# A change to a kernel

A Trainium2 kernel in raw Bass. Each change is traced through the code before it is run; then its result is given, and at the end why.

## The inputs

From the reference program:

~~~python
kernel_name = 'mk_prb_d1_jaxref_r8_5d4ddb'
_drawn_inputs = setup_inputs
def setup_inputs(seed: int=0):
    np.random.seed(seed)
    _w = jnp.asarray
    def _L0_attn_setup():
        import jax, jax.numpy as jnp
        import numpy as np
        B, S, D = (2, 256, 128)
        H, DH = (16, 64)
        SCALE = DH ** (-0.5)
        key = jax.random.key(seed)
        ks = jax.random.split(key, 5)
        def w(k, shape):
            return jax.random.normal(k, shape, dtype=jnp.float32) * 0.02
        return {'x': jax.random.normal(ks[0], (B, S, D), dtype=jnp.float32), 'Wq': w(ks[1], (D, H * DH)), 'Wk': w(ks[2], (D, H * DH)), 'Wv': w(ks[3], (D, H * DH)), 'Wo': w(ks[4], (H * DH, D)), 'bo': jnp.zeros((D,), dtype=jnp.float32)}
    _L0_attn_in = _L0_attn_setup()
    def _L0_ffn_setup():
        import jax, jax.numpy as jnp
        import numpy as np
        B, T, D, E = (4, 128, 128, 8)
        HD = 4 * D
        key = jax.random.key(seed)
        k1, k2, k3, k4 = jax.random.split(key, 4)
        std = 0.5 * D ** (-0.5)
        bound = 3.0 ** 0.5 * std
        x = jax.random.normal(k1, (B, T, D), dtype=jnp.float32)
        router_w = jax.random.normal(k2, (E, D), dtype=jnp.float32) * 0.02
        expert_fc = jax.random.uniform(k3, (E, D, HD), dtype=jnp.float32, minval=-bound, maxval=bound)
        expert_proj = jax.random.normal(k4, (E, D, HD), dtype=jnp.float32) * 0.02
        return {'x': x, 'router_w': router_w, 'expert_fc': expert_fc, 'expert_proj': expert_proj}
    _L0_ffn_in = _L0_ffn_setup()
    _d = {'L0_attn_x': _L0_attn_in['x'], 'L0_attn_Wq': _L0_attn_in['Wq'], 'L0_attn_Wk': _L0_attn_in['Wk'], 'L0_attn_Wv': _L0_attn_in['Wv'], 'L0_attn_Wo': _L0_attn_in['Wo'], 'L0_attn_bo': _L0_attn_in['bo'], 'L0_ffn_router_w': _L0_ffn_in['router_w'], 'L0_ffn_expert_fc': _L0_ffn_in['expert_fc'], 'L0_ffn_expert_proj': _L0_ffn_in['expert_proj']}
    _x0 = _d['L0_attn_x']
    _d['L0_attn_x'] = jax.random.normal(jax.random.fold_in(jax.random.key(seed), 1), (1, 2048, 128), dtype=_x0.dtype)
    del _x0
    return _d
def setup_inputs(seed=0):
    import zlib
    import numpy as np
    out = dict(_drawn_inputs(seed))
    spreads = {'L0_attn_bo': (0.0, 0.316)}
    factors = {'L0_attn_Wq': 8.0, 'L0_attn_Wk': 8.0, 'L0_attn_Wv': 8.0, 'L0_attn_Wo': 8.0}
    for name, (base, spread) in spreads.items():
        noise = np.random.default_rng([zlib.crc32(name.encode()), seed]).standard_normal(out[name].shape)
        drawn = base * np.exp(spread * noise) if base else spread * noise
        out[name] = jnp.asarray(drawn.astype(out[name].dtype))
    for name, factor in factors.items():
        out[name] = (out[name] * factor).astype(out[name].dtype)
    return out
~~~

## The kernel

This version passes the check below. Parts that the changes do not touch are left out, as marked.

~~~python
from contextlib import ExitStack
import numpy as np
import concourse.bass as bass
from concourse import mybir
F32 = mybir.dt.float32
F32R = mybir.dt.float32r
U32 = mybir.dt.uint32
I32 = mybir.dt.int32
ALU = mybir.AluOpType
ACT = mybir.ActivationFunctionType
AX = mybir.AxisListType
S, D, H, DH = 2048, 128, 16, 64
E, HD = 8, 512
P = 128
NT = S // P
QB = 512
JB = S // QB
TB = QB // P
PAIRS = H // 2
NB = PAIRS * JB
NC = HD // P
SCALE = DH ** -0.5
EPS = 1e-5
class Lin:
    def __init__(self, off, coef=0, i=None):
        self.off, self.coef, self.i = off, (coef if i is not None else 0), i
    def __add__(self, k):
        return Lin(self.off + k, self.coef, self.i)
    def __sub__(self, k):
        return self + (-k)
    def __floordiv__(self, k):
        assert self.coef % k == 0
        return Lin(self.off // k, self.coef // k, self.i)
    def __mod__(self, k):
        assert self.coef % k == 0
        return self.off % k
    def place(self, a, r=0):
        v = a * self.off + r
        return v if self.i is None else self.i * (a * self.coef) + v
    def times(self, a, r=0):
        assert self.i is None or a * self.off + r >= 1
        return self.place(a, r)
def wait(eng, sem, value):
    if isinstance(value, int) and value <= 0:
        return
    eng.wait_ge(sem, value)
def address(eng, value):
    return value if isinstance(value, int) else eng.snap(value)
LEAD = 8
UNITS = 2 * TB * JB
SLOTS = 6
BATCH = 4
AT_DEN, AT_KV, AT_Q, AT_WO, AT_NM, AT_T = 4, (1, 9), 7, 11, 11, 12
AT_INV, AT_ON = (4, 8), 9
AT_TOK, AT_UP, AT_DOWN = 2, 3, 6
TILES = NT + E - 1
TILE0 = 3
AT_Q2, AT_RANK = 2, 3
AT_PLACE, AT_OWN = (4, 8, 12), (1, 12)
SORT = [(0, kt) for kt in range(13, NT)] + [(1, kt) for kt in range(1, 14)]
FETCH = [(n, kt) for n in (NB - 4, NB - 3) for kt in (2, 5, 8, 11, 14)] + [(NB - 2, kt) for kt in range(2, 13, 2)]
BACK = (1, 2, 3, 5)
assert FETCH[0][0] >= TILE0 + TILES and len(SORT) == len(FETCH) == NT
def layer(nc, x, wq, wk, wv, wo, bo, router_wT, fc, projT, out):
    with ExitStack() as ctx:
        def sb(name, shape, dt=F32):
            return ctx.enter_context(nc.sbuf_tensor(name, shape, dt))
        def sem(name):
            return ctx.enter_context(nc.semaphore(name))
        def bank(name, n=1):
            return ctx.enter_context(nc.psum_tensor(name, [P, n * QB], F32))
        Y = sb("Y", [P, NT, D])
        xT, xhi, xlo = sb("xT", [P, S]), sb("xhi", [P, S], F32R), sb("xlo", [P, S], F32R)
        ident, ones = sb("ident", [P, P]), sb("ones", [P, P])
        own = [slice(0, DH), slice(DH, P)]
        other = [slice(DH, P), slice(0, DH)]
        maxrow = [slice(DH, DH + 1), slice(0, 1)]
        K1, K2 = ([[sb(f"{n}_{k}{h}", [P, S], F32R) for h in range(2)] for k in range(2)] for n in ("K1", "K2"))
        Q1, Q2 = ([[sb(f"{n}_{k}{h}", [P, QB], F32R) for h in range(2)] for k in range(JB)] for n in ("Q1", "Q2"))
        V = [sb(f"V{k}", [P, NT, P]) for k in range(2)]
        qhi, qlo, khi, klo = (sb(n, [P, QB], F32R) for n in ("qhi", "qlo", "khi", "klo"))
        wraw = [sb(f"wraw{k}", [P, 3, P]) for k in range(2)]
        whi = [sb(f"whi{k}", [P, 2, P], F32R) for k in range(2)]
        wlo = [sb(f"wlo{k}", [P, 2, P], F32R) for k in range(2)]
        wo_s = [sb(f"wo{k}", [P, D]) for k in range(2)]
        EX = [[sb(f"ex{h}{k}", [P, QB]) for k in range(SLOTS)] for h in range(2)]
        acc = [[sb(f"acc{h}{k}", [P, QB]) for k in range(2)] for h in range(2)]
        xn = V[1]
        back = xT[:, :].rearrange("p (t d) -> p t d", d=D)
        halves, mean_var = sb("halves", [P, NT, 6]), sb("mean_var", [P, NT, 2])
        std, rstd = sb("std", [P, NT]), sb("rstd", [P, NT])
        bob, eps = sb("bob", [P, D]), sb("eps", [P, 1])
# ... lines 93 to 106 left out
        sorted_x = nc.dram_tensor("sorted_x", (TILES * P, D), F32, kind="Internal").ap()
        sorted_y = nc.dram_tensor("sorted_y", (TILES * P, D), F32, kind="Internal").ap()
        osb, rd = sb("osb", [P, QB]), sb("rd", [P, QB])
        on = osb
        mx, nm = sb("mx", [P, 2, UNITS]), sb("nm", [P, 2, 2 * TB])
        mrow = sb("mrow", [2 * TB, P], F32R)
        MB = [bank(f"MB{k}") for k in range(3)]
        SB = [bank(f"SB{k}") for k in range(3)]
        OB, XB = bank("OB"), bank("XB")
        t_s, t_m, t_pv, t_q, t_k, t_v, t_den, t_wo, t_nm = (
            sem(f"t_{n}") for n in ("s", "m", "pv", "q", "k", "v", "den", "wo", "nm"))
        a_e, a_o, a_q, a_k, a_w, a_v, a_nm, a_den = (
            [sem("a_e0"), sem("a_e1")], *(sem(f"a_{n}") for n in ("o", "q", "k", "w", "v", "nm", "den")))
        v_m, v_nm, v_q, v_k, v_w, v_rd, v_y = (
            sem(f"v_{n}") for n in ("m", "nm", "q", "k", "w", "rd", "y"))
        sums = [[sem(f"sum{h}_{k}") for k in range(2)] for h in range(2)]
        g_on, g_c = sem("g_on"), sem("g_c")
        d_x, d_c = [sem(f"d_x{j}") for j in range(JB)], sem("d_c")
        v_half, v_mv, a_std, v_rs, v_xn, t_x, a_x, g_lo, g_y, g_i, g_z = (sem(n_) for n_ in (
            "v_half", "v_mv", "a_std", "v_rs", "v_xn", "t_x", "a_x", "g_lo", "g_y", "g_i", "g_z"))
        a_q0 = sem("a_q0")
        t_lg, t_rk, v_r, v_mask, v_slot, v_own, d_sort = (
            sem(n_) for n_ in ("t_lg", "t_rk", "v_r", "v_mask", "v_slot", "v_own", "d_sort"))
        d_tile, t_tok, t_up, t_down, a_tok, a_up, a_res, g_hid, d_res, d_back, v_back = (
            sem(n_) for n_ in ("d_tile", "t_tok", "t_up", "t_down", "a_tok", "a_up", "a_res", "g_hid", "d_res",
                               "d_back", "v_back"))
        d_q, d_nm = ([sem(f"d_{n}{k}") for k in range(JB)] for n in ("q", "nm"))
        d_k, d_w, d_wo = ([sem(f"d_{n}{k}") for k in range(2)] for n in ("k", "w", "wo"))
        d_k0 = [sem(f"d_k0{c}") for c in range(JB)]
        d_q0 = sem("d_q0_")
        v_on = sem("v_on")
        d_out = sem("d_out")
        QD, KD = 6 * 16, 6 * 16
        def unit(n, kt, h):
            g = UNITS + 2 * kt + h + LEAD
            return n + g // UNITS, g % UNITS
        def in_ring(i):
            return i if i < 2 else (i + 1) % 3
        def ring_before(n, i):
            return (n - 1, {0: 29, 1: 30, 4: 31}[i]) if i in (0, 1, 4) else (n, i - (2 if i < 4 else 3))
        def on_pool(n, kt):
            return kt % BATCH == 1 or (kt % BATCH == 2 and n.off != 1)
        def ex_slot(kt):
            return SLOTS - 1 if kt == NT - 1 else kt % (SLOTS - 1)
        def slot_before(n, kt):
            if kt == NT - 1:
                return n - 1, kt
            return (n, kt - SLOTS + 1) if kt >= SLOTS - 1 else (n - 1, kt + NT - SLOTS)
        def added(n, kt):
            return (n // 2).times(NT - 1, max(kt, 1))
        def kv_jobs(n):
            j = n % JB
            return [("k" if j < 2 else "v", n // JB + 1, 2 * (j % 2) + c) for c in range(2)]
        def q_jobs(n, kt):
            if n.i is None and n.off == 0:
                return [Lin(2)] * (kt == AT_Q2) + [Lin(3)] * (kt == AT_WO)
            return [n + 3] * (kt == AT_Q and before(n, NB - 3))
        def schedule(eng, first, block, last):
            first()
            block(Lin(0))
            for n in range(1, NB):
                block(Lin(n))
            last()
        def before(n, limit):
            return n.i is not None or n.off < limit
        def q_ready(eng, m):
            wait(eng, d_q[m % JB], (m // JB).times(QD, QD))
        BETWEEN = {3: ("v", 0), 7: ("v", 1), 11: ("v", 2), 15: ("v", 3), 19: ("q", 1),
                   21: ("r", 0), 23: ("r", 1), 25: ("r", 2), 27: ("r", 3)}
        START = [SB[0], SB[1], OB, XB]
        TX = [MB[0], MB[1], MB[2], SB[2]]
        ORDER = [r * JB + c for c in range(JB) for r in range(2 * TB)]
        LAST = [SB[0], SB[1], MB[0], MB[1]]
        def k_ready(eng, pair):
            wait(eng, d_k[pair % 2], (pair // 2).times(JB * KD, JB * KD))
        def chunk(a, j):
            return a[:, j * TB:(j + 1) * TB, :]
        def over(a, n):
            return a.unsqueeze(2).to_broadcast([P, a.shape[1], n])
        def under(a, n):
            return a.unsqueeze(1).to_broadcast([P, n, a.shape[1]])
        def has_tile(n):
            return TILE0 <= n.off < TILE0 + TILES
        with nc.Block() as block:
            @block.sync
            def _(sp):
                def load_w(pair):
                    k, cols = pair % 2, bass.ds(address(sp, pair.place(P)), P)
                    wait(sp, t_v, pair.times(JB, -JB))
                    for n, w in enumerate((wq, wk, wv)):
                        sp.dma_start(wraw[k][:, n, :], w[:, cols]).then_inc(d_w[k], 16)
                def load_wo(pair):
                    rows = bass.ds(address(sp, pair.place(P)), P)
                    if pair.i is not None or pair.off:
                        wait(sp, t_wo, pair.times(JB, 1 - JB))
                    sp.dma_start(wo_s[pair % 2][:, :], wo[rows, :]).then_inc(d_wo[pair % 2], 16)
                def copy(dst, src, s):
                    sp.dma_start(dst.bitcast(F32), src.bitcast(F32)).then_inc(s, 16)
                def spread_q(m):
                    k = m % JB
                    wait(sp, v_q, m.times(1, 1))
                    for h in range(2):
                        copy(Q1[k][h][own[h], :], qhi[own[h], :], d_q[k])
                        copy(Q2[k][h][own[h], :], qhi[own[h], :], d_q[k])
                        copy(Q1[k][h][other[h], :], qlo[own[h], :], d_q[k])
                def spread_k(pair, c):
                    k, q = pair % 2, slice(c * QB, (c + 1) * QB)
                    wait(sp, v_k, pair.times(JB, c + 1))
                    for h in range(2):
                        copy(K1[k][h][own[h], q], khi[own[h], :], d_k[k])
                        copy(K1[k][h][other[h], q], khi[own[h], :], d_k[k])
                        copy(K2[k][h][own[h], q], klo[own[h], :], d_k[k])
                def spread_k0(c):
                    q = slice(c * QB, (c + 1) * QB)
                    sp.wait_ge(a_k, c + 1)
                    for h in range(2):
                        copy(K1[0][h][other[h], q], K1[0][h][own[h], q], d_k0[c])
                def spread_q0():
                    sp.wait_ge(v_q, 1)
                    for h in range(2):
                        copy(Q1[0][h][other[h], :], qlo[own[h], :], d_q0)
                def place_max(m):
                    k = m % JB
                    wait(sp, a_nm, m.times(1, 1))
                    wait(sp, g_c, 1)
                    for h in range(2):
                        copy(Q2[k][h][maxrow[h], :], mrow[h * TB:(h + 1) * TB, :], d_nm[k])
                def load_tile(r):
                    e = sp.value_load(owner_i[0:1, bass.ds(r.place(1), 1)], min_val=0, max_val=E - 1)
                    sp.dma_start(tok[:, :], sorted_x[bass.ds(r.place(P), P), :]).then_inc(d_tile, 16)
                    sp.dma_start(w1[:, :], fc[bass.ds(e, 1), :, :].rearrange("e d h -> d (e h)")).then_inc(d_tile, 16)
                    sp.dma_start(w2[:, :, :], projT[bass.ds(e, 1), :, :].rearrange("e (c p) d -> p (e c) d", p=P))\
                      .then_inc(d_tile, 16)
                def store_tile(r):
                    wait(sp, a_res, r.times(1, 1))
                    sp.dma_start(sorted_y[bass.ds(r.place(P), P), :], res[:, :]).then_inc(d_res, 16)
# ... lines 243 to 291 left out
                def last():
                    ov = out.rearrange("o (t p) d -> p (o t) d", p=P)
                    for j in range(JB - 1):
                        sp.wait_ge(v_y, NB - JB + j + 1)
                        sp.wait_ge(v_back, j + 1)
                        sp.dma_start(chunk(ov, j), chunk(Y, j)).then_inc(d_out, 16)
                    for q in range(TB):
                        k = NT - TB + q
                        sp.wait_ge(v_y, NB + q)
                        sp.dma_start(ov[:, k:k + 1, :], Y[:, k:k + 1, :]).then_inc(d_out, 16)
                    sp.wait_ge(d_out, 16 * (JB - 1 + TB))
                schedule(sp, first, one, last)
            @block.gpsimd
            def _(pool):
                def add(n, kt, h):
                    a, done = acc[h][n % 2], sums[h][n % 2]
                    wait(pool, a_e[h], n.times(NT, kt + 1))
                    if kt == 1:
                        src = EX[h][0]
                    else:
                        wait(pool, done, added(n, kt - 1))
                        src = a
                    pool.tensor_tensor(a[:, :], src[:, :], EX[h][ex_slot(kt)][:, :], ALU.add).then_inc(done, 1)
                def normalise(n):
                    wait(pool, v_rd, n.times(2, 2))
                    wait(pool, a_o, n.times(1, 1))
                    pool.tensor_tensor(on[:, :], osb[:, :], rd[:, :], ALU.mult).then_inc(g_on, 1)
                def square(r):
                    wait(pool, a_up, r.times(1, 1))
                    pool.tensor_tensor(hid[:, :], up[:, :], up[:, :], ALU.mult).then_inc(g_hid, 1)
                def indexed(k):
                    return bass.IndirectOffsetOnAxis(ap=slot[:, k:k + 1], axis=0)
                def low_x(j):
                    q = slice(j * QB, (j + 1) * QB)
                    pool.wait_ge(a_x, j + 1)
                    pool.tensor_tensor(xlo[:, q], xT[:, q], xhi[:, q], ALU.subtract).then_inc(g_lo, 1)
                def sort_tokens(ks):
                    pool.wait_ge(v_slot, 1)
                    pool.wait_ge(d_res, 16)
                    for k in ks:
                        pool.indirect_dma_start(sorted_x, indexed(k), xn[:, k, :], None).then_inc(d_sort, 16)
                def fetch_results(ks):
                    pool.wait_ge(d_res, 16 * (TILES + 1))
                    pool.wait_ge(t_v, NB)
                    for k in ks:
                        pool.indirect_dma_start(back[:, k, :], None, sorted_y, indexed(k)).then_inc(d_back, 16)
                def first():
# ... lines 339 to 342 left out
                    pool.affine_select(out=ident[:, :], in_=ident[:, :], compare_op=ALU.not_equal, fill=1.0,
                                       base=0, pattern=[[-1, P]], channel_multiplier=1).then_inc(g_i, 1)
                    pool.memset(ones[:, :], 1.0).then_inc(g_i, 1)
                    pool.wait_ge(g_i, 5)
                    pool.affine_select(out=before_p[:, :], in_=ones[:, :], compare_op=ALU.is_gt, fill=0.0,
# ... lines 348 to 372 left out
                    for j in range(JB):
                        pool.wait_ge(v_xn, j + 1)
                        pool.tensor_tensor(chunk(Y, j), chunk(Y, j), under(bob[:, :], TB), ALU.add).then_inc(g_y, 1)
                def one(n):
                    for kt in range(1, NT):
# ... lines 378 to 390 left out
            def _(act):
                def exps(n, kt):
                    for h in range(2):
                        wait(act, t_s, n.times(2 * NT, 2 * kt + h + 1))
                        old = slot_before(n, kt)
                        if old[0].i is not None or old[0].off >= 0:
                            wait(act, t_pv, old[0].times(NT, old[1] + 1))
                            wait(act, sums[h][old[0] % 2], added(*old))
                        act.activation(EX[h][ex_slot(kt)][:, :], SB[in_ring(2 * kt + h)][:, :], ACT.Exp).then_inc(a_e[h], 1)
                def split_w(pair):
                    k = pair % 2
                    wait(act, d_w[k], (pair // 2).times(48, 48))
                    wait(act, t_q, pair.times(JB, -JB))
                    act.activation(whi[k][:, :, :], wraw[k][:, 0:2, :], ACT.Copy).then_inc(a_w, 1)
                def high_q(m):
                    wait(act, t_q, m.times(1, 1))
                    q_ready(act, m - 1)
                    act.activation(qhi[:, :], XB[:, :], ACT.Copy, scale=SCALE).then_inc(a_q, 1)
# ... lines 409 to 423 left out
                def max_rows(m):
                    wait(act, t_nm, m.times(1, 1))
                    if not (m.i is None and m.off == 0):
                        old = m - 1
                        wait(act, d_nm[old % JB], (old // JB).times(32, 32))
                    act.activation(mrow[:, :], XB[0:2 * TB, 0:P], ACT.Copy).then_inc(a_nm, 1)
                def take_o(n):
                    wait(act, t_pv, n.times(NT, NT))
                    act.activation(osb[:, :], OB[:, :], ACT.Copy).then_inc(a_o, 1)
                def take_sums(n):
                    wait(act, t_den, n.times(1, 1))
                    act.activation(rd[:, :], XB[:, :], ACT.Copy).then_inc(a_den, 1)
                def root(j):
                    c = slice(j * TB, (j + 1) * TB)
                    act.wait_ge(v_mv, j + 1)
                    act.activation(std[:, c], mean_var[:, c, 1:2].rearrange("p t o -> p (t o)"), ACT.Sqrt,
                                   bias=eps[:, 0:1]).then_inc(a_std, 1)
                def turned(j):
                    q = slice(j * QB, (j + 1) * QB)
                    act.wait_ge(t_x, j + 1)
                    act.activation(xhi[:, q], TX[j][:, :], ACT.Copy)
                    act.activation(xT[:, q], TX[j][:, :], ACT.Copy).then_inc(a_x, 1)
                def high_k0(c):
                    act.wait_ge(t_k, c + 1)
                    for h in range(2):
                        ins = act.activation(K1[0][h][own[h], c * QB:(c + 1) * QB], START[c][own[h], :], ACT.Copy)
                    ins.then_inc(a_k, 1)
                def high_q0():
                    act.wait_ge(t_q, 1)
                    for h in range(2):
                        ins = act.activation(Q1[0][h][own[h], :], SB[0][own[h], :], ACT.Copy, scale=SCALE)
                    ins.then_inc(a_q, 1)
                def copy_q0():
                    act.wait_ge(a_q, 1)
                    for h in range(2):
                        ins = act.activation(Q2[0][h][own[h], :], Q1[0][h][own[h], :], ACT.Copy)
                    ins.then_inc(a_q0, 1)
                def copy_tokens(r):
                    wait(act, t_tok, r.times(1, 1))
                    act.activation(tokT[:, :], XB[:, 0:P], ACT.Copy).then_inc(a_tok, 1)
                def rectify(r):
                    wait(act, t_up, r.times(1, 1))
                    act.activation(up[:, :], XB[:, :], ACT.Relu).then_inc(a_up, 1)
                def take_result(r):
                    wait(act, t_down, r.times(1, 1))
                    wait(act, d_res, r.times(16, 16))
                    act.activation(res[:, :], XB[:, 0:D], ACT.Copy).then_inc(a_res, 1)
# ... lines 471 to 520 left out
            def _(dve):
                def maxima(m, i, u=None):
                    u = i if u is None else u
                    wait(dve, t_m, m.times(UNITS, i + 1))
                    dve.tensor_reduce(mx[:, m % 2, u:u + 1], MB[in_ring(i)][:, :], AX.X, ALU.max).then_inc(v_m, 1)
                def minus_max(m):
                    wait(dve, v_m, m.times(UNITS, UNITS))
                    wait(dve, t_nm, m.times(1, -1))
                    dve.tensor_reduce(nm[:, m % 2, :], mx[:, m % 2, :].rearrange("p (a b) -> p a b", b=JB), AX.X,
                                      ALU.max, negate=True).then_inc(v_nm, 1)
                def add(n, kt):
                    a = acc[0][n % 2]
                    wait(dve, a_e[0], n.times(NT, kt + 1))
                    if kt == 1:
                        src = EX[0][0]
                    else:
                        wait(dve, sums[0][n % 2], added(n, kt - 1))
                        src = a
                    dve.tensor_tensor(a[:, :], src[:, :], EX[0][ex_slot(kt)][:, :], ALU.add).then_inc(sums[0][n % 2], 1)
                def add_own(n, kt):
                    for t in range(max(kt - BATCH + 1, 1), kt + 1):
                        if not on_pool(n, t):
                            add(n, t)
                    if kt == 0 and before(n - 1, NB) and not (n.i is None and n.off == 0):
                        for t in range(NT - BATCH + 1, NT):
                            if not on_pool(n - 1, t):
                                add(n - 1, t)
                def low_w(pair):
                    k = pair % 2
                    wait(dve, a_w, pair.times(1, 1))
                    dve.tensor_tensor(wlo[k][:, :, :], wraw[k][:, 0:2, :], whi[k][:, :, :], ALU.subtract).then_inc(v_w, 1)
                def statistics(j):
                    tiles = range(j * TB, (j + 1) * TB)
                    dve.wait_ge(d_x[j], 16)
                    for k in tiles:
                        ins = dve.bn_stats(halves[:, k, :], Y[:, k, :])
                    ins.then_inc(v_half, 1)
                    dve.wait_ge(v_half, j + 1)
                    for k in tiles:
                        ins = dve.bn_aggr(mean_var[:, k, :], halves[:, k, :])
                    ins.then_inc(v_mv, 1)
                def rows(j):
                    c = slice(j * TB, (j + 1) * TB)
                    dve.wait_ge(a_std, j + 1)
                    dve.reciprocal(rstd[:, c], std[:, c]).then_inc(v_rs, 1)
                    dve.wait_ge(v_rs, j + 1)
                    for k in range(j * TB, (j + 1) * TB):
                        ins = dve.tensor_scalar(xn[:, k, :], Y[:, k, :], mean_var[:, k, 0:1], rstd[:, k:k + 1],
                                                ALU.subtract, ALU.mult)
                    ins.then_inc(v_xn, 1)
                def low_k0(c):
                    q = slice(c * QB, (c + 1) * QB)
                    dve.wait_ge(a_k, c + 1)
                    for h in range(2):
                        ins = dve.tensor_tensor(K2[0][h][own[h], q], START[c][own[h], :], K1[0][h][own[h], q], ALU.subtract)
                    ins.then_inc(v_k, 1)
                def low_q0():
                    dve.wait_ge(a_q, 1)
                    for h in range(2):
                        ins = dve.scalar_tensor_tensor(out=qlo[own[h], :], in0=SB[0][own[h], :], scalar=SCALE,
                                                       in1=Q1[0][h][own[h], :], op0=ALU.mult, op1=ALU.subtract)
                    ins.then_inc(v_q, 1)
                routed = [0]
                def step(ins):
                    routed[0] += 1
                    ins.then_inc(v_r, 1)
                    dve.wait_ge(v_r, routed[0])
                def choose():
                    logit = XB[:, 0:NT * E].rearrange("p (t e) -> p e t", e=E)
                    by_tile = logit.rearrange("p e t -> p t e")
                    dve.wait_ge(t_lg, 1)
                    dve.wait_ge(g_i, 6)
                    step(dve.tensor_reduce(top[:, :], by_tile, AX.X, ALU.max))
                    step(dve.tensor_tensor(pick[:, :, :], logit, under(top[:, :], E), ALU.is_equal))
                    step(dve.tensor_tensor(pick[:, :, :], pick[:, :, :], over(falling[:, :], NT), ALU.mult))
                    step(dve.tensor_reduce(top[:, :], pick[:, :, :].rearrange("p e t -> p t e"), AX.X, ALU.max))
                    dve.tensor_tensor(mask[:, :, :], pick[:, :, :], under(top[:, :], E), ALU.is_equal).then_inc(v_mask, 1)
                def rank(part):
                    if part == 0:
                        count_tokens()
                    elif part == 1:
                        first_tiles()
                    else:
                        find_slots()
                def count_tokens():
                    earlier = XB[:, 0:NT * E].rearrange("p (e t) -> p e t", e=E)
                    dve.wait_ge(t_rk, 1)
                    step(dve.tensor_copy(total[:, :, :].rearrange("p e t -> p (e t)"), XB[:, NT * E:2 * NT * E]))
                    dve.tensor_copy(place[:, :, :], earlier).then_inc(v_mask, 1)
                    step(dve.tensor_tensor_scan(cum[:, :, :].rearrange("p e t -> p (e t)"),
                                                gate[:, :, :].rearrange("p e t -> p (e t)"),
                                                total[:, :, :].rearrange("p e t -> p (e t)"), 0.0, ALU.mult, ALU.add))
                    dve.wait_ge(v_mask, 2)
                    step(dve.tensor_tensor(place[:, :, :], place[:, :, :], cum[:, :, :], ALU.add))
                    step(dve.tensor_tensor(place[:, :, :], place[:, :, :], total[:, :, :], ALU.subtract))
                def first_tiles():
                    step(dve.tensor_tensor(total[:, :, :], cum[:, :, NT - 1:NT].to_broadcast([P, E, NT]),
                                           under(tokens_in[:, :], E), ALU.is_gt))
                    step(dve.tensor_reduce(tiles_of[:, :], total[:, :, :], AX.X, ALU.add))
                    step(dve.tensor_tensor_scan(end[:, :], one_e[:, :], tiles_of[:, :], 0.0, ALU.mult, ALU.add))
                    step(dve.tensor_tensor(first_tile[:, :], end[:, :], tiles_of[:, :], ALU.subtract))
                    step(dve.scalar_tensor_tensor(out=place[:, :, :], in0=over(first_tile[:, :], NT), scalar=float(P),
                                                  in1=place[:, :, :], op0=ALU.mult, op1=ALU.add))
                def find_slots():
                    step(dve.tensor_tensor(place[:, :, :], place[:, :, :], mask[:, :, :], ALU.mult))
                    step(dve.tensor_reduce(top[:, :], place[:, :, :].rearrange("p e t -> p t e"), AX.X, ALU.add))
                    dve.tensor_copy(slot[:, :], top[:, :]).then_inc(v_slot, 1)
                def find_owners():
                    step(dve.tensor_tensor(past[:, :, :], over(tile_no[:, :], E), under(end[:, :], TILES), ALU.is_ge))
                    step(dve.tensor_reduce(owner[:, :], past[:, :, :], AX.X, ALU.add))
                    dve.tensor_scalar(owner_i[:, :], owner[:, :], float(E - 1), None, ALU.min).then_inc(v_own, 1)
                def take_back(j):
                    dve.wait_ge(d_back, 16 * NT)
                    dve.wait_ge(v_y, NB - 2)
                    dve.tensor_tensor(chunk(Y, j), chunk(Y, j), chunk(back, j), ALU.add).then_inc(v_back, 1)
                def low_q(m):
                    wait(dve, a_q, m.times(1, 1))
                    dve.scalar_tensor_tensor(out=qlo[:, :], in0=XB[:, :], scalar=SCALE, in1=qhi[:, :],
                                             op0=ALU.mult, op1=ALU.subtract).then_inc(v_q, 1)
                def low_k(pair, c):
                    wait(dve, a_k, pair.times(JB, c + 1))
                    dve.tensor_tensor(klo[:, :], XB[:, :], khi[:, :], ALU.subtract).then_inc(v_k, 1)
                def invert(n, part):
                    cols = slice(part * QB // 2, (part + 1) * QB // 2)
                    wait(dve, a_den, n.times(1, 1))
                    dve.reciprocal(rd[:, cols], rd[:, cols]).then_inc(v_rd, 1)
                def sum_up(n):
                    wait(dve, t_wo, n.times(1, 1))
                    if n.off == NB - 2:
                        dve.wait_ge(v_back, JB)
                    y = Y[:, (n % JB) * TB:(n % JB + 1) * TB, :].rearrange("p t d -> p (t d)")
                    dve.tensor_tensor(y, XB[:, :], y, ALU.add).then_inc(v_y, 1)
                def first():
                    statistics(0)
                    statistics(1)
                    for s_ in range(1, JB + 3):
# ... lines 657 to 666 left out
                        if s_ == 3:
                            low_q0()
                    for u in range(UNITS):
                        maxima(Lin(0), u, ORDER[u])
                        if u in BETWEEN:
                            kind, c = BETWEEN[u]
                            if kind == "q":
                                low_q(Lin(c))
                            elif kind == "r" and c == JB - 1:
                                choose()
                    minus_max(Lin(0))
                    for u in range(LEAD):
                        maxima(Lin(1), u)
                def one(n):
                    start = n.i is None and n.off == 0
                    for kt in range(NT):
                        for h in range(2):
                            m, u = unit(n, kt, h)
                            if before(m, NB):
                                maxima(m, u)
                        if kt == AT_NM and before(n, NB - 1):
                            minus_max(n + 1)
                        if kt in AT_KV and before(n, NB - JB):
                            kind, pair, c = kv_jobs(n)[AT_KV.index(kt)]
                            if kind == "k":
                                low_k(pair, c)
                        for m in q_jobs(n, kt):
                            low_q(m)
                        if kt == 0 and n % JB == 0 and before(n, NB - JB):
                            low_w(n // JB + 1)
                        if kt % BATCH == 0:
                            add_own(n, kt)
                        if kt in AT_INV and not start:
                            invert(n - 1, AT_INV.index(kt))
                        if start and kt in AT_PLACE:
                            rank(AT_PLACE.index(kt))
                        if (n.off, kt) == AT_OWN:
                            find_owners()
                        if n.off == NB - 1 and kt in BACK:
                            take_back(BACK.index(kt))
                        if kt == AT_WO:
                            if start:
                                dve.wait_ge(g_y, JB)
                            else:
                                sum_up(n - 1)
                def last():
                    def cols(q):
                        return slice(q * P, (q + 1) * P)
                    def invert_tile(q):
                        dve.reciprocal(rd[:, cols(q)], XB[:, cols(q)]).then_inc(v_rd, 1)
                    def normalise_tile(q):
                        dve.wait_ge(v_rd, 2 * (NB - 1) + q + 1)
                        dve.wait_ge(a_o, NB)
                        dve.tensor_tensor(on[:, cols(q)], osb[:, cols(q)], rd[:, cols(q)], ALU.mult).then_inc(v_on, 1)
                    def sum_tile(q):
                        y = Y[:, NT - TB + q, :]
                        dve.wait_ge(v_back, JB)
                        dve.wait_ge(t_wo, NB + q)
                        dve.tensor_tensor(y, LAST[q][:, 0:P], y, ALU.add).then_inc(v_y, 1)
                    for t in range(NT - BATCH + 1, NT):
                        if not on_pool(Lin(NB - 1), t):
                            add(Lin(NB - 1), t)
                    dve.wait_ge(t_den, NB)
                    for q in range(TB + 2):
                        if q < TB:
                            invert_tile(q)
                        if 1 <= q < TB + 1:
                            normalise_tile(q - 1)
                        if q >= 2:
                            sum_tile(q - 2)
                schedule(dve, first, one, last)
            @block.tensor
            def _(pe):
                freed = [None]
                def take_spare(sem_, value):
                    if freed[0]:
                        wait(pe, *freed[0])
                    freed[0] = (sem_, value)
                def turn_x(j):
                    pe.wait_ge(v_xn, j + 1)
                    for k in range(TB):
                        mm = pe.transpose(TX[j][:, k * P:(k + 1) * P], xn[:, j * TB + k, :], ident[:, :])
                    mm.then_inc(t_x, 1)
                def logits(j):
                    if j == 0:
                        take_spare(v_mask, 1)
                        pe.wait_ge(d_c, 32)
                    for k in range(j * TB, (j + 1) * TB):
                        mm = pe.matmul(XB[:, k * E:(k + 1) * E], xT[:, k * P:(k + 1) * P], rw[:, :], start=True, stop=True)
                    if j == JB - 1:
                        mm.then_inc(t_lg, 1)
                def ranks():
                    take_spare(v_mask, 2)
                    pe.wait_ge(g_i, 6)
                    pe.wait_ge(v_mask, 1)
                    chosen = mask[:, :, :].rearrange("p e t -> p (e t)")
                    pe.matmul(XB[:, 0:NT * E], before_p[:, :], chosen, start=True, stop=True)
                    pe.matmul(XB[:, NT * E:2 * NT * E], ones[:, :], chosen, start=True, stop=True).then_inc(t_rk, 1)
                def turn_tokens(r):
                    take_spare(a_tok, r.times(1, 1))
                    wait(pe, d_tile, r.times(48, 48))
                    pe.transpose(XB[:, 0:P], tok[:, :], ident[:, :]).then_inc(t_tok, 1)
                def expert_up(r):
                    take_spare(a_up, r.times(1, 1))
                    wait(pe, a_tok, r.times(1, 1))
                    for c in range(NC):
                        mm = pe.matmul(XB[:, c * P:(c + 1) * P], w1[:, c * P:(c + 1) * P], tokT[:, :], start=True, stop=True)
                    mm.then_inc(t_up, 1)
                def expert_down(r):
                    take_spare(a_res, r.times(1, 1))
                    wait(pe, g_hid, r.times(1, 1))
                    for c in range(NC):
                        mm = pe.matmul(XB[:, 0:D], hid[:, c * P:(c + 1) * P], w2[:, c, :], start=(c == 0), stop=(c == NC - 1))
                    mm.then_inc(t_down, 1)
                def scores(n, kt, h):
                    par, k, keys = (n // JB) % 2, n % JB, slice(kt * P, (kt + 1) * P)
                    tile = SB[in_ring(2 * kt + h)]
                    m, i = ring_before(n, 2 * kt + h)
                    wait(pe, a_e[i % 2], m.times(NT, i // 2 + 1))
                    if kt == 0 and h == 0:
                        q_ready(pe, n)
                    pe.matmul(tile[:, :], K1[par][h][:, keys], Q1[k][h][:, :], start=True, stop=False)
                    if kt == 0 and h == 0:
                        wait(pe, d_nm[k], (n // JB).times(32, 32))
                        wait(pe, g_c, 1)
                    pe.matmul(tile[:, :], K2[par][h][:, keys], Q2[k][h][:, :], start=False, stop=True).then_inc(t_s, 1)
                def max_unit(m, i, u=None):
                    u = i if u is None else u
                    h, q, c = u // (TB * JB), u // JB % TB, u % JB
                    par, k = (m // JB) % 2, m % JB
                    m0, i0 = ring_before(m, i)
                    wait(pe, v_m, m0.times(UNITS, i0 + 1))
                    if i == 0 and (m.i is not None or m.off):
                        q_ready(pe, m)
                        k_ready(pe, m // JB)
                    pe.matmul(MB[in_ring(i)][:, :], Q1[k][h][:, q * P:(q + 1) * P],
                              K1[par][h][:, c * QB:(c + 1) * QB], start=True, stop=True).then_inc(t_m, 1)
                def times_v(n, kt, tiles):
                    for h in range(2):
                        wait(pe, a_e[h], n.times(NT, kt + tiles))
                    if kt == 0:
                        wait(pe, a_o, n.times(1))
                        wait(pe, a_v, (n // JB).times(JB, JB))
                    for k in range(kt, kt + tiles):
                        for h in (0, 1) if (k - kt) % 2 == 0 else (1, 0):
                            mm = pe.matmul(OB[own[h], :], V[(n // JB) % 2][:, k, own[h]], EX[h][ex_slot(k)][:, :],
                                           start=(k == 0), stop=(k == NT - 1))
                    mm.then_inc(t_pv, tiles)
                def split_product(w, par, c, XB):
                    q = slice(c * QB, (c + 1) * QB)
                    pe.matmul(XB[:, :], whi[par][:, w, :], xhi[:, q], start=True, stop=False)
                    pe.matmul(XB[:, :], wlo[par][:, w, :], xhi[:, q], start=False, stop=False)
                    return pe.matmul(XB[:, :], whi[par][:, w, :], xlo[:, q], start=False, stop=True)
                def make_q(m, bank=XB):
                    if bank is XB:
                        take_spare(v_q, m.times(1, 1))
                    wait(pe, v_w, (m // JB).times(1, 1))
                    split_product(0, (m // JB) % 2, m % JB, bank).then_inc(t_q, 1)
                def make_kv(kind, pair, c, bank=XB):
# ... lines 826 to 830 left out
                    else:
                        take_spare(a_v, pair.times(JB, c + 1))
                        wait(pe, d_w[pair % 2], (pair // 2).times(48, 48))
                        for k in range(TB):
                            tok = slice((c * TB + k) * P, (c * TB + k + 1) * P)
                            mm = pe.matmul(XB[:, k * P:(k + 1) * P], xT[:, tok], wraw[pair % 2][:, 2, :],
                                           start=True, stop=True)
                        mm.then_inc(t_v, 1)
                def denominators(n):
                    take_spare(a_den, n.times(1, 1))
                    for h in range(2):
                        wait(pe, sums[h][n % 2], added(n, NT - 1))
                    for h in range(2):
                        mm = pe.matmul(XB[own[h], :], ones[:, 0:DH], acc[h][n % 2][:, :], start=True, stop=True)
                    mm.then_inc(t_den, 1)
                def project(n):
                    take_spare(v_y, n.times(1, 1))
                    pair = n // JB
                    wait(pe, g_on, n.times(1, 1))
                    wait(pe, d_wo[pair % 2], (pair // 2).times(16, 16))
                    for q in range(TB):
                        mm = pe.matmul(XB[:, q * P:(q + 1) * P], on[:, q * P:(q + 1) * P], wo_s[pair % 2][:, :],
                                       start=True, stop=True)
                    mm.then_inc(t_wo, 1)
                def turn_max(m):
                    take_spare(a_nm, m.times(1, 1))
                    wait(pe, v_nm, m.times(1, 1))
                    pe.transpose(XB[0:2 * TB, 0:P], nm[:, m % 2, :], ident[:, :]).then_inc(t_nm, 1)
                def first():
                    pe.wait_ge(g_i, 4)
                    for j in range(JB + 1):
                        if j < JB:
                            turn_x(j)
                        if j == 3:
                            pe.wait_ge(v_k, 1)
                            make_q(Lin(0), SB[0])
                        if j:
                            pe.wait_ge(g_lo, j)
                            make_kv("k", Lin(0), j - 1, START[j - 1])
                    pe.wait_ge(a_x, JB)
                    pe.wait_ge(d_q0, 32)
                    for u in range(UNITS):
                        if u % (2 * TB) == 0:
                            pe.wait_ge(d_k0[u // (2 * TB)], 32)
                        max_unit(Lin(0), u, ORDER[u])
                        if u in BETWEEN:
                            kind, c = BETWEEN[u]
                            if kind == "v":
                                make_kv("v", Lin(0), c)
                            elif kind == "q":
                                make_q(Lin(c))
                            else:
                                logits(c)
                    turn_max(Lin(0))
                    for u in range(LEAD):
                        max_unit(Lin(1), u)
                def one(n):
                    start = n.i is None and n.off == 0
                    for kt in range(NT):
# ... lines 890 to 892 left out
                            if before(m, NB):
                                max_unit(m, u)
                        if start and kt == AT_RANK:
                            ranks()
                        if has_tile(n):
                            if kt == AT_TOK:
                                turn_tokens(n - TILE0)
                            if kt == AT_UP:
                                expert_up(n - TILE0)
                            if kt == AT_DOWN:
                                expert_down(n - TILE0)
                        if kt in AT_KV and before(n, NB - JB):
                            make_kv(*kv_jobs(n)[AT_KV.index(kt)])
                        for m in q_jobs(n, kt):
                            make_q(m)
                        if kt == AT_WO and not start:
                            project(n - 1)
                        if kt == AT_T and before(n, NB - 1):
                            turn_max(n + 1)
                        if kt == AT_DEN and not start:
                            denominators(n - 1)
                        if kt % BATCH == 0:
                            if kt:
                                times_v(n, kt - BATCH, BATCH)
                            elif not start:
                                times_v(n - 1, NT - BATCH, BATCH)
                        if kt == NT - 1 and n.i is None and n.off == NB - 1:
                            times_v(n, NT - BATCH, BATCH - 1)
                def last():
                    times_v(Lin(NB - 1), NT - 1, 1)
                    denominators(Lin(NB - 1))
                    pe.wait_ge(v_m, UNITS * NB)
                    for q in range(TB):
                        pe.wait_ge(v_on, q + 1)
                        pe.matmul(LAST[q][:, 0:P], on[:, q * P:(q + 1) * P], wo_s[(PAIRS - 1) % 2][:, :],
                                  start=True, stop=True).then_inc(t_wo, 1)
                schedule(pe, first, one, last)
def kernel(L0_attn_x, L0_attn_Wq, L0_attn_Wk, L0_attn_Wv, L0_attn_Wo, L0_attn_bo, L0_ffn_router_w, L0_ffn_expert_fc,
           L0_ffn_expert_proj):
    import concourse.bacc as bacc
    from concourse.bass_utils import run_bass_kernel_spmd
    nc = bacc.Bacc("TRN2", target_bir_lowering=False, num_devices=1)
    ins = {
        "x": L0_attn_x, "wq": L0_attn_Wq, "wk": L0_attn_Wk, "wv": L0_attn_Wv, "wo": L0_attn_Wo, "bo": L0_attn_bo,
        "router_wT": np.asarray(L0_ffn_router_w).T, "fc": L0_ffn_expert_fc,
        "projT": np.asarray(L0_ffn_expert_proj).transpose(0, 2, 1),
    }
    ins = {n: np.ascontiguousarray(a) for n, a in ins.items()}
    aps = [nc.dram_tensor(n, a.shape, mybir.dt.from_np(a.dtype), kind="ExternalInput").ap() for n, a in ins.items()]
    out = nc.dram_tensor("out", (1, S, D), F32, kind="ExternalOutput").ap()
    layer(nc, *aps, out)
    r = run_bass_kernel_spmd(nc, [ins], core_ids=[0])
    return r.results[0]["out"]
~~~

## The check

Each version is built for the chip and then run in the instruction-level simulator with its race detector on. The run must end, and the outputs must be finite and agree with the reference within bounds. A version can fail by a data race, a semaphore race, a deadlock, NaN or inf, wrong values, a read of memory that it has not written, or a refusal by the build. The simulator fills memory that was never written with NaN and refuses most reads of bytes that still belong to an earlier tile.

## Change 1, to the kernel above

~~~diff
--- before.py
+++ after.py
@@ -58,8 +58,8 @@
 AT_Q2, AT_RANK = 2, 3
 AT_PLACE, AT_OWN = (4, 8, 12), (1, 12)
 SORT = [(0, kt) for kt in range(13, NT)] + [(1, kt) for kt in range(1, 14)]
-FETCH = [(n, kt) for n in (NB - 4, NB - 3) for kt in (2, 5, 8, 11, 14)] + [(NB - 2, kt) for kt in range(2, 13, 2)]
-BACK = (1, 2, 3, 5)
+FETCH = [(n, kt) for n in (NB - 4, NB - 3) for kt in (2, 4, 6, 8, 11, 14)] + [(NB - 2, kt) for kt in range(1, 8, 2)]
+BACK = (12, 13, 14, 15)
 assert FETCH[0][0] >= TILE0 + TILES and len(SORT) == len(FETCH) == NT
 def layer(nc, x, wq, wk, wv, wo, bo, router_wT, fc, projT, out):
     with ExitStack() as ctx:
@@ -134,7 +134,7 @@
         d_k, d_w, d_wo = ([sem(f"d_{n}{k}") for k in range(2)] for n in ("k", "w", "wo"))
         d_k0 = [sem(f"d_k0{c}") for c in range(JB)]
         d_q0 = sem("d_q0_")
-        v_on = sem("v_on")
+        v_y0 = sem("v_y0")
         d_out = sem("d_out")
         QD, KD = 6 * 16, 6 * 16
         def unit(n, kt, h):
@@ -145,6 +145,8 @@
         def ring_before(n, i):
             return (n - 1, {0: 29, 1: 30, 4: 31}[i]) if i in (0, 1, 4) else (n, i - (2 if i < 4 else 3))
         def on_pool(n, kt):
+            if n.off == NB - 1 or (n.off == NB - 2 and kt >= 9):
+                return False
             return kt % BATCH == 1 or (kt % BATCH == 2 and n.off != 1)
         def ex_slot(kt):
             return SLOTS - 1 if kt == NT - 1 else kt % (SLOTS - 1)
@@ -176,7 +178,7 @@
         START = [SB[0], SB[1], OB, XB]
         TX = [MB[0], MB[1], MB[2], SB[2]]
         ORDER = [r * JB + c for c in range(JB) for r in range(2 * TB)]
-        LAST = [SB[0], SB[1], MB[0], MB[1]]
+        LAST = [SB[0:2], MB[0:2]]
         def k_ready(eng, pair):
             wait(eng, d_k[pair % 2], (pair // 2).times(JB * KD, JB * KD))
         def chunk(a, j):
@@ -694,7 +696,12 @@
                             low_q(m)
                         if kt == 0 and n % JB == 0 and before(n, NB - JB):
                             low_w(n // JB + 1)
-                        if kt % BATCH == 0:
+                        if n.off == NB - 1:
+                            if kt == 0:
+                                add_own(n, kt)
+                            else:
+                                add(n, kt)
+                        elif kt % BATCH == 0:
                             add_own(n, kt)
                         if kt in AT_INV and not start:
                             invert(n - 1, AT_INV.index(kt))
@@ -702,7 +709,7 @@
                             rank(AT_PLACE.index(kt))
                         if (n.off, kt) == AT_OWN:
                             find_owners()
-                        if n.off == NB - 1 and kt in BACK:
+                        if n.off == NB - 2 and kt in BACK:
                             take_back(BACK.index(kt))
                         if kt == AT_WO:
                             if start:
@@ -710,30 +717,23 @@
                             else:
                                 sum_up(n - 1)
                 def last():
-                    def cols(q):
-                        return slice(q * P, (q + 1) * P)
-                    def invert_tile(q):
-                        dve.reciprocal(rd[:, cols(q)], XB[:, cols(q)]).then_inc(v_rd, 1)
-                    def normalise_tile(q):
-                        dve.wait_ge(v_rd, 2 * (NB - 1) + q + 1)
-                        dve.wait_ge(a_o, NB)
-                        dve.tensor_tensor(on[:, cols(q)], osb[:, cols(q)], rd[:, cols(q)], ALU.mult).then_inc(v_on, 1)
-                    def sum_tile(q):
+                    def sum_head(q, h):
                         y = Y[:, NT - TB + q, :]
-                        dve.wait_ge(v_back, JB)
-                        dve.wait_ge(t_wo, NB + q)
-                        dve.tensor_tensor(y, LAST[q][:, 0:P], y, ALU.add).then_inc(v_y, 1)
-                    for t in range(NT - BATCH + 1, NT):
-                        if not on_pool(Lin(NB - 1), t):
-                            add(Lin(NB - 1), t)
+                        if h == 0:
+                            dve.wait_ge(v_back, JB)
+                            dve.wait_ge(t_wo, NB + q // 2)
+                        else:
+                            dve.wait_ge(v_y0, q + 1)
+                        dve.scalar_tensor_tensor(out=y, in0=LAST[q // 2][h][:, q * P:(q + 1) * P], scalar=rd[:, 2 * q + h:2 * q + h + 1],
+                                                 in1=y, op0=ALU.mult, op1=ALU.add).then_inc((v_y0, v_y)[h], 1)
                     dve.wait_ge(t_den, NB)
-                    for q in range(TB + 2):
-                        if q < TB:
-                            invert_tile(q)
-                        if 1 <= q < TB + 1:
-                            normalise_tile(q - 1)
-                        if q >= 2:
-                            sum_tile(q - 2)
+                    dve.reciprocal(rd[:, 0:2 * TB], XB[:, 0:2 * TB]).then_inc(v_rd, 1)
+                    dve.wait_ge(v_rd, 2 * (NB - 1) + 1)
+                    sum_head(0, 0)
+                    for q in range(TB):
+                        if q + 1 < TB:
+                            sum_head(q + 1, 0)
+                        sum_head(q, 1)
                 schedule(dve, first, one, last)
             @block.tensor
             def _(pe):
@@ -920,12 +920,23 @@
                             times_v(n, NT - BATCH, BATCH - 1)
                 def last():
                     times_v(Lin(NB - 1), NT - 1, 1)
-                    denominators(Lin(NB - 1))
+                    n = Lin(NB - 1)
+                    take_spare(v_rd, 2 * (NB - 1) + 1)
+                    for h in range(2):
+                        wait(pe, sums[h][n % 2], added(n, NT - 1))
+                    for q in range(TB):
+                        for h in range(2):
+                            mm = pe.matmul(XB[:, 2 * q + h:2 * q + h + 1], acc[h][n % 2][:, q * P:(q + 1) * P], ones[:, 0:1],
+                                           start=True, stop=True)
+                    mm.then_inc(t_den, 1)
+                    pe.wait_ge(a_o, NB)
                     pe.wait_ge(v_m, UNITS * NB)
                     for q in range(TB):
-                        pe.wait_ge(v_on, q + 1)
-                        pe.matmul(LAST[q][:, 0:P], on[:, q * P:(q + 1) * P], wo_s[(PAIRS - 1) % 2][:, :],
-                                  start=True, stop=True).then_inc(t_wo, 1)
+                        for h in range(2):
+                            mm = pe.matmul(LAST[q // 2][h][:, q * P:(q + 1) * P], osb[own[h], q * P:(q + 1) * P],
+                                           wo_s[(PAIRS - 1) % 2][own[h], :], start=True, stop=True)
+                        if q % 2:
+                            mm.then_inc(t_wo, 1)
                 schedule(pe, first, one, last)
 def kernel(L0_attn_x, L0_attn_Wq, L0_attn_Wk, L0_attn_Wv, L0_attn_Wo, L0_attn_bo, L0_ffn_router_w, L0_ffn_expert_fc,
            L0_ffn_expert_proj):
~~~

### Trace

1. The hunks in order.
 - `FETCH` has new (block, kt) points. `BACK` becomes (12, 13, 14, 15).
 - Semaphore `v_on` goes and `v_y0` comes.
 - `on_pool` is False for all of block NB-1 and for kt >= 9 of NB-2. This touches `acc[0]` and `sums[0]`.
 - `LAST` becomes [[SB0, SB1], [MB0, MB1]].
 - DVE block NB-1 calls `add(n, kt)` at every kt above 0.
 - `take_back` moves to block NB-2.
 - DVE `last` now does one reciprocal of `XB[:, 0:8]` and eight `sum_head`.
 - PE `last` now does eight one-column matmuls into XB and eight K=64 matmuls into SB0, SB1, MB0, MB1.

2. `FETCH`. NB = 32. Blocks 28 and 29 give six entries each and block 30 gives kt 1, 3, 5, 7: 16 = NT, so the assert holds. FETCH[0][0] = 28 >= 3 + 23 = 26. The pool loop is `for kt in range(1, NT)`, so kt = 1 is reachable. The lines that dispatch the fetch are left out. `fetch_results` itself waits `d_res` 16*24 and `t_v` NB. The last v job is in block 27 at kt 9, so the xT bytes behind `back` are free once that wait passes.

3. Does `take_back` in block 30 meet its waits? It waits `d_back` 256; the last fetch is issued at pool block 30, kt 7. Pool's adds need only early `a_e` and `sums` values there, none from DVE kt >= 12. It also waits `v_y` >= 30. `sum_up(29)` runs at kt 11 of block 30 and gives exactly 30, before kt 12 in DVE order. `BACK.index` gives j = 0..3, so `v_back` reaches 4. `sum_up(30)` then waits `v_back` 4. SP's chunk stores wait `v_y` 29, 30, 31 and `v_back` 1, 2, 3. Chunk 0 was last summed by `sum_up(28)` and is written again only by `take_back(0)`, which counts as `v_back` 1. Ordered.

4. Is every head-0 add made once? In block 30, Pool has 1, 2, 5, 6. DVE has 3, 4 at kt 4; 7, 8 at kt 8; 9..12 at kt 12. At DVE block 31, kt 0, `add_own` sees on_pool(30, 13..15) False and adds 13, 14, 15. In block 31 its own range at kt 0 is empty, then kt 1..15 call `add` once each, and Pool has none if the left-out dispatch uses `on_pool`. The removed tail loop would have repeated adds, and its work is covered. Each add beyond kt 1 waits the previous value of the one chain, so mixed engines cannot meet each other's count.

5. Does add(31, 1), newly on DVE, overwrite `acc[0][1]` under a reader? The last reader is `denominators(29)` on PE in block 30. DVE ran `invert(29)` there after `a_den` 30, which follows `t_den` 30. That also follows the last write of the buffer and the last increment of `sums[0][1]`. Its sources need `a_e[0]` 31*16+2, which is waited. Closed.

6. Can the new DVE order deadlock?
 - In block 30, exps(14) needs add(30, 9), made at DVE kt 12 after exps(12) at most; `maxima` has no unit there, since unit(30, 12, 0) gives g = 64 and m = 32.
 - exps(31, 0) needs add(30, 10), also made at kt 12. exps(31, 3) needs add(30, 13), made at DVE kt 0 of block 31, needing exps(30, 15) only.
 - In block 31, add(31, 11) needs scores 11. exps(11) needs t_pv past 6, given by `times_v` at PE kt 8. DVE then waits `t_wo` 31 from `project(30)`, whose `g_on` needs DVE's inverts at kt 4 and 8, already issued.
 - exps(16 - 1) reuses slot 5 of block 30, added at kt 0.
 No cycle appears in the printed lines.

7. PE `last`, denominators. `take_spare` waits the pending (v_y, 31), so DVE has read the last projection from XB. The sums waits are 15*15+15 = 240 for n = 31. The operands are lhsT = `acc[h][1][:, qP:(q+1)P]`, [128 keys, 128 queries], and rhs = ones [128, 1], giving [128, 1] per query in column 2q+h. The columns are disjoint and complete with start=True; the Trainium skill's PSUM page says start clears bits and not data, so earlier columns stay. The increment on the eighth makes `t_den` 32, as DVE waits.

8. Who may still use `rd` when the reciprocal writes `rd[:, 0:8]`? Pool's `normalise(30)` read it; its `g_on` gated `project(30)`, whose `t_wo` 31 DVE waited in `sum_up(30)`. `v_rd` was 2*31 = 62; it becomes 63, the value waited before the scalar is used. That wait covers the stale-scalar warning of the VectorE page.

9. PE `last`, projection. `osb` is written by `take_o(31)`, and PE waits `a_o` 32. No printed line normalises it now, as DVE's in-place multiply is gone; Pool's `last` is left out, but DVE did this block before. Rows own[h] hold head h, and wo rows own[h] match: both start at partition 0 or 64. K = 64, M = 128, N = 128. Scaling the head result by its query's reciprocal after the product is algebraically the same. The `d_wo` wait for pair 7 was met by project(28..30).

10. Banks. Before SB0 and SB1 are overwritten, `times_v(31, 15, 1)` waits both `a_e` to 512, so every exp has read. MB0 and MB1 have `v_m` 1024. Do different row tiles write one bank together? h=0 goes only to SB0/MB0 and h=1 only to SB1/MB1, so each bank gets a single row tile. DVE reads SB only after `t_wo` 32, set on q=1, h=1, the last SB write; the skill's TensorE page states matmuls complete in order. MB reads need `t_wo` 33, set at q=3. `NB + q // 2` gives 32, 32, 33, 33. No bank collision.

11. DVE `sum_head`. The order is (0,0), (1,0), (0,1), (2,0), (1,1), (3,0), (2,1), (3,1). The h=1 call waits `v_y0` q+1; DVE runs in order, so the (q+1)th increment is that of (q,0). `v_y` goes 31+q+1 = 32+q, which SP waits as NB+q. Each has one PSUM tensor and one SBUF tensor, both [128, 128], and a [P, 1] fp32 scalar at column at most 7: legal. Y of chunk 3 was last written by `take_back(3)`, and `v_back` 4 is waited. `SB[0:2]` slices a Python list, so `LAST[q // 2][h]` is a bank.

12. `v_on` has no remaining printed use. A left-out use cannot be settled here.

13. Weighing: counts, banks and reuse all close. The riskiest new access is the K=64 product into SB0/SB1 and its DVE read, closed by the per-head banks and `dve.wait_ge(t_wo, NB + q // 2)`. Next is DVE's add(31, 1) on `acc[0][1]`, closed by `a_den`. Some doubt remains for the left-out pool and scalar dispatch. The forecast is a pass.

Verdict before the run: it passes the check (chance of passing: 87 in 100).

### Result

The version passed the check. It also gave the right result on a Trainium2 chip.

## Why change 1 passed

A near version failed with a data race:

~~~text
PsumBankConflict: PSUM bank conflict (core 0): DVE READ(SB0) and the earlier PE WRITE(SB0) both use PSUM bank 3, partitions 0-31, and nothing orders them: the earlier instruction is PE instruction #4890 and engine DVE is only synchronized with PE instructions through #4885.
Prior Instruction I-19710 :  PE Matmult out=[dt.float32@SB0_set+384:[[512, 128], [1, 128]]] in=[dt.float32@wo1_set:[[128, 64], [1, 128]], dt.float32@osb_set+384:[[512, 64], [1, 128]]] start_tensor_calc=True stop_tensor_calc=True tile_size=(64, 128) tile_position=(0, 0) 
[cut]
~~~

From that version to this one:

~~~diff
--- before.py
+++ after.py
@@ -179,5 +179,5 @@
         TX = [MB[0], MB[1], MB[2], SB[2]]
         ORDER = [r * JB + c for c in range(JB) for r in range(2 * TB)]
-        LAST = [SB[0], SB[1]]
+        LAST = [SB[0:2], MB[0:2]]
         def k_ready(eng, pair):
             wait(eng, d_k[pair % 2], (pair // 2).times(JB * KD, JB * KD))
@@ -722,8 +722,8 @@
                         if h == 0:
                             dve.wait_ge(v_back, JB)
-                            dve.wait_ge(t_wo, NB + q)
+                            dve.wait_ge(t_wo, NB + q // 2)
                         else:
                             dve.wait_ge(v_y0, q + 1)
-                        dve.scalar_tensor_tensor(out=y, in0=LAST[h][:, q * P:(q + 1) * P], scalar=rd[:, 2 * q + h:2 * q + h + 1],
+                        dve.scalar_tensor_tensor(out=y, in0=LAST[q // 2][h][:, q * P:(q + 1) * P], scalar=rd[:, 2 * q + h:2 * q + h + 1],
                                                  in1=y, op0=ALU.mult, op1=ALU.add).then_inc((v_y0, v_y)[h], 1)
                     dve.wait_ge(t_den, NB)
@@ -931,9 +931,11 @@
                     mm.then_inc(t_den, 1)
                     pe.wait_ge(a_o, NB)
+                    pe.wait_ge(v_m, UNITS * NB)
                     for q in range(TB):
                         for h in range(2):
-                            mm = pe.matmul(LAST[h][:, q * P:(q + 1) * P], osb[own[h], q * P:(q + 1) * P],
+                            mm = pe.matmul(LAST[q // 2][h][:, q * P:(q + 1) * P], osb[own[h], q * P:(q + 1) * P],
                                            wo_s[(PAIRS - 1) % 2][own[h], :], start=True, stop=True)
-                        mm.then_inc(t_wo, 1)
+                        if q % 2:
+                            mm.then_inc(t_wo, 1)
                 schedule(pe, first, one, last)
 def kernel(L0_attn_x, L0_attn_Wq, L0_attn_Wk, L0_attn_Wv, L0_attn_Wo, L0_attn_bo, L0_ffn_router_w, L0_ffn_expert_fc,
~~~

The easiest break is the tail, where PE projects the last block while DVE folds the products into Y. The PSUM page states the rule: PE and DVE must not use one bank and quadrant at once, even at disjoint columns.

The near version had `LAST = [SB[0], SB[1]]`, so all four q shared a bank per head, and `mm.then_inc(t_wo, 1)` fired for every q. The message names a PE write to `SB0_set+384`, which is q=3, h=0, as #4890. DVE was synchronized only through #4885. With the eight matmuls numbered in sequence, #4885 is q=0, h=1, so the reader is likely `sum_head(0, 0)` after `t_wo` 32. The message does not name its q.

Here `LAST = [SB[0:2], MB[0:2]]` puts q=0,1 in SB0 and SB1, and q=2,3 in MB0 and MB1. `if q % 2:` raises `t_wo` to 32 after the last SB write and to 33 after the last MB write. `dve.wait_ge(t_wo, NB + q // 2)` therefore opens a bank only when PE has finished with it. PE may still write MB while DVE reads SB. `pe.wait_ge(v_m, UNITS * NB)` holds those MB writes until the 1024 maxima have been read. One head per bank keeps each bank to one row tile.

The trace in hindsight. The forecast was right. Step 10 decided it: the last SB write raises `t_wo` to 32, the last MB write to 33, and DVE waits 32, 32, 33, 33. Step 13 credits "the per-head banks" too; the near version also had those, so against the DVE read it is the grouping by q // 2 and the wait that protect. Steps 2, 3, 4 and 9 rested in part on left-out Pool and ACT dispatch. The passing run supports them for this build, and it settles the doubt in step 12 about a left-out use of `v_on`.

To carry over. When a tail lets one engine read PSUM products while TensorE still writes others, group the products by bank. Check that each read waits for the last write into its bank, not just for the write of its own columns.
